# A change to a kernel

A Trainium2 kernel in Tile for eight cores. Each change is traced through the code before it is run; then its result is given, and at the end why.

## The inputs

From the reference program:

~~~python
kernel_name = 'mk_macaron_d1_jaxref_r4_713f3a'
~~~

The reference program's inputs, by name, type and shape, before any split over the cores:

~~~text
L0_attn_x: bfloat16 [8, 512, 256]
L0_attn_Wqkv: bfloat16 [4, 768, 256]
L0_attn_bqkv: bfloat16 [4, 768]
L0_attn_Wo: bfloat16 [4, 256, 256]
L0_attn_bo: bfloat16 [4, 256]
L0_ffn_Wc: bfloat16 [256, 32, 4]
L0_ffn_bc: bfloat16 [32, 4]
L0_ffn_W1: bfloat16 [32, 4, 256, 32]
L0_ffn_b1: bfloat16 [32, 4, 32]
L0_ffn_W2: bfloat16 [32, 4, 256, 32]
L0_ffn_b2: bfloat16 [32, 4, 256]
~~~

## The kernel

This version passes the check below.

~~~python
from contextlib import ExitStack
from concourse import mybir
from concourse.masks import make_identity
from concourse.libnrt import PhysicalAddress, logical_to_physical_core_id
from concourse.replica_groups import get_dma_mask_from_physical
CH = ("core_a", "core_b", "hbm")
BF = mybir.dt.bfloat16
F32 = mybir.dt.float32
ALU = mybir.AluOpType
ACTF = mybir.ActivationFunctionType
AX = mybir.AxisListType
ENG = mybir.EngineType
def input_shard_spec():
    return {
        "L0_attn_x": (CH, None, None),
        "L0_ffn_W1": (CH, None, None, None),
        "L0_ffn_W2": (CH, None, None, None),
        "L0_attn_Wqkv": (("core_a", "core_b"), "hbm", None),
        "L0_attn_Wo": (("core_a", "core_b"), "hbm", None),
    }
def kernel(tc, ins, outs):
    nc = tc.nc
    x = ins["L0_attn_x"]
    out = outs[0]
    with (
        tc.sbuf_pool(name="per", bufs=1) as per,
        tc.sbuf_pool(name="wk", bufs=2) as wk,
        tc.psum_pool(name="ps", bufs=1) as ps,
    ):
        turn = {"A": 0, "B": 0}
        ring = {"A": ("S", "T"), "B": ("Q", "C", "K", "C")}
        nbuf = {"S": 2, "T": 2, "C": 2, "Q": 1, "K": 1}
        def bank(tag, dt=F32, shape=None):
            shape = shape or ([128, 512] if dt == F32 else [128, 1024])
            if tag in turn:
                r = ring[tag]
                t = r[turn[tag] % len(r)]
                turn[tag] += 1
                tag = t
            return ps.tile(shape, dt, name="bk" + tag, tag=tag, bufs=nbuf[tag])
        pid = nc.sync.partition_id()
        w1s = per.tile([128, 16, 64], BF, name="w1s")
        xb = per.tile([128, 4, 256], BF, name="xb")
        wc = per.tile([128, 2, 128], BF, name="wc")
        w2s = per.tile([128, 4, 8, 32], BF, name="w2s")
        tieL = per.tile([128, 128], BF, name="tieL")
        was = per.tile([128, 4, 256], BF, name="was")
        b1 = per.tile([128, 128], BF, name="b1")
        b2 = per.tile([128, 256], BF, name="b2")
        bqkv = per.tile([128, 768], BF, name="bqkv")
        bo = per.tile([128, 256], BF, name="bo")
        nc.vector.memset(tieL[:], 0.0)
        nc.vector.memset(tieL[0:3, :], 1.0)
        nc.vector.memset(bqkv[:], 0.0)
        with tc.manual_schedule(engines={ENG.SP, ENG.Activation}):
            nc.sync.dma_start(out=w1s[:], in_=ins["L0_ffn_W1"][:, :, :, :].rearrange("e s (p h) f -> p (e s) (h f)", h=2))
            nc.scalar.dma_start(out=xb[:], in_=x[0].rearrange("(k p) d -> p k d", p=128))
            nc.sync.dma_start(out=wc[:], in_=ins["L0_ffn_Wc"][:, :, :].rearrange("(h p) e s -> p h (e s)", p=128))
            nc.scalar.dma_start(out=w2s[:].rearrange("p e q f -> p e (q f)"), in_=ins["L0_ffn_W2"][:, :, :, :].rearrange("e s (p q) f -> (s p) e (q f)", q=8))
            nc.sync.dma_start(out=tieL[0:1, :], in_=ins["L0_ffn_bc"][:, :].rearrange("e s -> (e s)").unsqueeze(0))
            nc.sync.dma_start(out=bqkv[0:4, :], in_=ins["L0_attn_bqkv"][:, :])
            nc.sync.dma_start(out=b1[:], in_=ins["L0_ffn_b1"][:, :, :].rearrange("e s f -> e (s f)").unsqueeze(0).to_broadcast([4, 32, 128]))
            nc.sync.dma_start(out=b2[:], in_=ins["L0_ffn_b2"][:, :, :].rearrange("e s d -> (e s) d"))
        order = tc.manual_schedule(engines={ENG.PE, ENG.DVE, ENG.Activation, ENG.Pool})
        order.__enter__()
        W1 = per.tile([128, 8, 1024], BF, name="W1")
        W2 = [per.tile([128, 8, 512], BF, name=f"W2{h}") for h in range(2)]
        WQ = per.tile([128, 8, 768], BF, name="WQ")
        WO = per.tile([128, 8, 256], BF, name="WO")
        ident = per.tile([128, 128], BF, name="ident")
        warm = per.tile([1, 1], F32, name="warm")
        nc.vector.memset(warm[:], 0.0)
        nc.scalar.activation(warm[:], warm[:], ACTF.Exp)
        mhalf = per.tile([128, 2], F32, name="mhalf")
        nc.vector.memset(mhalf[:], -0.5)
        tieF = per.tile([3, 32], F32, name="tieF")
        tieV = per.tile([3, 32], F32, name="tieV")
        tieH = per.tile([3, 32], BF, name="tieH")
        tieR = per.tile([128, 32], BF, name="tieR")
        masks = per.tile([128, 2], F32, name="masks")
        auxm = per.tile([128, 2], F32, name="auxm")
        ablk = per.tile([128, 32, 4, 16], BF, name="ablk")
        dmask = per.tile([128, 64], BF, name="dmask")
        bvD = per.tile([128, 2, 4, 128], BF, name="bvD")
        b2p = per.tile([128, 256], BF, name="b2p")
        bop = per.tile([128, 256], F32, name="bop")
        x1r = per.tile([128, 4, 256], F32, name="x1r")
        mpads = [per.tile([128, 2, 272], BF, name=f"mpad{j}") for j in range(4)]
        vps = [per.tile([128, 16, 17], BF, name=f"vp{j}") for j in range(4)]
        x1 = per.tile([128, 4, 256], F32, name="x1")
        x2 = per.tile([128, 4, 256], F32, name="x2")
        x1h = per.tile([128, 4, 256], BF, name="x1h")
        x1l = per.tile([128, 4, 256], BF, name="x1l")
        bof = per.tile([128, 256], F32, name="bof")
        ident2 = per.tile([128, 128], BF, name="ident2")
        xaT = per.tile([128, 2, 4, 128], BF, name="xaT")
        oTs = [per.tile([128, 2, 128], BF, name=f"oT{i}") for i in range(3)]
        oTp = per.tile([128, 2, 128, 4], BF, name="oTp")
        yTs = per.tile([128, 2, 128, 4], BF, name="yTs")
        ym = [per.tile([128, 256], BF, name=f"ym{j}") for j in range(4)]
        ys = [per.tile([128, 8, 256], BF, name=f"ys{j}") for j in range(4)]
        lns = {}
        def ln_t(v, k):
            st = wk.tile([128, 6], F32, name="st", tag="st", bufs=4)
            nc.vector.bn_stats(st[:], v)
            lns["t", k] = st
        def ln_pair(k, eps=1e-5):
            mv = wk.tile([128, 2, 2], F32, name="mvp", tag="mvp", bufs=2)
            for j in range(2):
                nc.vector.bn_aggr(mv[:, j], lns["t", k + j][:])
            ve = wk.tile([128, 2], F32, name="vep", tag="vep", bufs=2)
            nc.vector.tensor_scalar(ve[:], mv[:, :, 1], eps, None, ALU.add)
            rs = wk.tile([128, 2], F32, name="rsp", tag="rsp", bufs=2)
            nc.gpsimd.tensor_tensor(rs[:], ve[:], mhalf[:], ALU.pow)
            for j in range(2):
                lns["m", k + j], lns["r", k + j] = mv[:, j], rs[:, j:j + 1]
        def ln_a(v, o, k):
            nm = wk.tile([128, 1], F32, name="nm", tag="nm", bufs=4)
            nc.vector.scalar_tensor_tensor(nm[:], lns["m", k][:, 0:1], -1.0, lns["r", k], ALU.mult, ALU.mult)
            nc.scalar.activation(o, v, ACTF.Identity, bias=nm[:], scale=lns["r", k])
        def ln_p(v, o, k):
            nc.vector.tensor_scalar(o, v, lns["m", k][:, 0:1], lns["r", k], ALU.subtract, ALU.mult)
        def transposed(xn, k):
            pt = bank("S", BF, [128, 2, 128])
            for h in range(2):
                nc.tensor.transpose(pt[:, h, :], xn[:, k, h * 128:(h + 1) * 128], ident[:])
            return pt
        xn1 = wk.tile([128, 4, 256], BF, name="xn", tag="xn")
        make_identity(nc, ident[:])
        nc.gpsimd.iota(tieF[:], pattern=[[1, 32]], base=0, channel_multiplier=0, allow_small_or_imprecise_dtypes=True)
        nc.vector.memset(dmask[:], 0.0)
        for s in range(4):
            nc.vector.memset(dmask[32 * s:32 * s + 32, 16 * s:16 * s + 16], 1.0)
        nc.vector.tensor_scalar(ident2[:], ident[:], 2.0, None, ALU.mult)
        nc.vector.tensor_scalar(tieV[:], tieF[:], 1e-6 / 31.0, None, ALU.mult)
        nc.vector.tensor_copy(tieH[:], tieV[:])
        nc.vector.memset(tieR[:], 0.0)
        nc.vector.tensor_sub(tieR[0:3, :], tieV[:], tieH[:])
        nc.vector.tensor_copy(tieR[0:2, :], tieH[0:2, :])
        nc.vector.memset(tieR[0:1, :], 1.0)
        idv = ident[:].rearrange("p (r q c) -> p q r c", r=4, q=2)
        for q in range(2):
            nc.vector.tensor_reduce(masks[:, q:q + 1], idv[:, q], AX.XY, ALU.add)
            nc.vector.tensor_reduce(auxm[:, q:q + 1], idv[:, 1 - q, :, 0:1], AX.XY, ALU.add)
        for b in (1, 3):
            nc.gpsimd.memset(ablk[:, 8 * b:8 * b + 8], 0.0)
        w1m = per.tile([128, 4, 2, 4, 32], BF, name="w1m")
        nc.vector.tensor_copy(w1m[:].rearrange("p e h s f -> p e s h f"),
                              w1s[:].rearrange("p (e s) (h f) -> p e s h f", s=4, h=2))
        W1v = W1[:].rearrange("p r (e h q) -> p (r e) h q", e=4, h=2)
        WQv = WQ[:].rearrange("p r (c h q) -> p r c h q", c=3, h=2)
        WOv = WO[:].rearrange("p r (h q) -> p r h q", h=2)
        stack = ExitStack()
        cc = stack.enter_context(tc.collective(replica_groups=[list(range(8))],
                                               shared_outs=[W1[:], W2[0][:], W2[1][:], WQ[:], WO[:]], sems=5))
        def send(j, dst, src):
            inc = cc.remote_dma_broadcast_einops(dst[:], src, remote_sem=cc.sems[j], repeat="R p f -> S p R f")
            return lambda: cc.wait_inc(cc.sems[j], inc, acquire=[dst[:]])
        arrive = send(0, W1, w1m[:].rearrange("p a b c d -> p (a b c d)"))
        arrive()
        w2m = [per.tile([128, 4, 128], BF, name=f"w2m{h}") for h in range(2)]
        def flip_w2(h):
            nc.vector.transpose(out=w2m[h][:], in_=w2s[:, :, 4 * h:4 * h + 4, :].rearrange("p e q f -> p e (q f)"))
        ln_t(xb[:, 0, :], 0)
        ln_t(xb[:, 1, :], 1)
        ln_pair(0)
        ln_t(xb[:, 2, :], 2)
        ln_t(xb[:, 3, :], 3)
        ln_p(xb[:, 0, :], xn1[:, 0, :], 0)
        ln_pair(2)
        ln_p(xb[:, 1, :], xn1[:, 1, :], 1)
        flip_w2(0)
        ln_p(xb[:, 2, :], xn1[:, 2, :], 2)
        ln_p(xb[:, 3, :], xn1[:, 3, :], 3)
        flip_w2(1)
        def send_w2():
            waits = [send(1 + h, W2[h], w2m[h][:].rearrange("p a b -> p (a b)")) for h in range(2)]
            for w in waits:
                w()
            late = [(was[:, 0:3, :], ins["L0_attn_Wqkv"][0].rearrange("(c p) d -> p c d", p=128), was[0:1, 0, 0:1]),
                    (was[:, 3, :], ins["L0_attn_Wo"][0], was[0:1, 3, 0:1]),
                    (bo[:], ins["L0_attn_bo"][:, :].unsqueeze(0).to_broadcast([32, 4, 256]), bo[0:1, 0:1])]
            for d, i, t in late:
                nc.gpsimd.memset(t, 0.0)
            for d, i, t in late:
                nc.sync.dma_start(out=d, in_=i)
            nc.gpsimd.memset(bvD[:], 0.0)
            nc.gpsimd.tensor_copy(b2p[:].rearrange("p (c b) -> p b c", c=8), b2[:].rearrange("p (b c) -> p b c", c=8))
            for j in range(4):
                nc.gpsimd.memset(mpads[j][:], 0.0)
                nc.gpsimd.memset(vps[j][:], 1.0)
            nc.gpsimd.memset(oTp[:], 0.0)
            nc.gpsimd.memset(yTs[:], 0.0)
        def bias_constants():
            pb = bank("A", BF, [128, 2, 4])
            for j in range(2):
                nc.tensor.transpose(pb[:, j, :], bqkv[0:4, (4 + j) * 128:(5 + j) * 128], ident[0:4, 0:4])
            for i in range(4):
                nc.vector.tensor_copy(bvD[:, :, i, i::4], pb[:, 0:2, i:i + 1].to_broadcast([128, 2, 32]))
        def send_wa():
            nc.gpsimd.tensor_scalar(bo[:], bo[:], 0.25, 0.0, ALU.mult, ALU.add)
            pt = bank("A", BF)
            for c in range(4):
                for h in range(2):
                    nc.tensor.transpose(pt[:, (c * 2 + h) * 128:(c * 2 + h + 1) * 128],
                                        was[:, c, h * 128:(h + 1) * 128], ident[:])
            waits = []
            quarter = lambda o, i: nc.scalar.activation(o, i, ACTF.Identity, scale=0.25)
            for j, dst, a, b, copy in ((3, WQ, 0, 768, nc.vector.tensor_copy), (4, WO, 768, 1024, quarter)):
                wam = per.tile([128, b - a], BF, name=f"wam{j}")
                copy(wam[:], pt[:, a:b])
                waits.append(send(j, dst, wam[:]))
            for w in waits:
                w()
            stack.close()
        def fill(tag, n, cold=False):
            b = bank(tag)
            for _ in range(n):
                nc.tensor.matmul(b[:], ident[:], (bqkv[:, 0:512] if cold else W1[:, 0, 0:512]), start=True, stop=True)
        def ffn(src, dst, xn, pre=None, post=None):
            permT = wk.tile([128, 512], BF, name="permT", tag="permT")
            perm = wk.tile([128, 4, 128], BF, name="perm", tag="perm")
            G = wk.tile([128, 2, 128, 16], BF, name="G", tag="G", bufs=1)
            wb, gb, xnT, ib = {}, {}, {}, {}
            def turn(k):
                wb[k] = bank("C" if pre and k > 1 else "AB"[k // 2])
                pt = wb[k][:, 0:128].bitcast(BF)
                for h in range(2):
                    nc.tensor.transpose(pt[:, h * 128:(h + 1) * 128], xn[:, k, h * 128:(h + 1) * 128], ident[:])
                nc.tensor.matmul(wb[k][:, 128:256].rearrange("p (n t) -> p n t", t=32), tieL[:],
                                 tieR[:].unsqueeze(1).to_broadcast([128, 4, 32]), start=True, stop=False)
                xnT[k] = wk.tile([128, 2, 128], BF, name="xnT", tag="xnT", bufs=4)
                nc.scalar.copy(xnT[k][:].rearrange("p h t -> p (h t)"), pt)
            def logits(k):
                lg = wb[k][:, 128:256].rearrange("p (n t) -> p n t", t=32)
                for h in range(2):
                    nc.tensor.matmul(lg, wc[:, h, :], xnT[k][:, h, :], start=False, stop=(h == 1))
            def pick(*ks):
                mx = {k: wk.tile([128, 4], F32, name="mx", tag="mx", bufs=4) for k in ks}
                lg = {k: wb[k][:, 128:256].rearrange("p (n t) -> p n t", t=32) for k in ks}
                for k in ks:
                    nc.vector.tensor_reduce(mx[k][:], lg[k], AX.X, ALU.max)
                for k in ks:
                    nc.vector.tensor_tensor(permT[:, 128 * k:128 * k + 128].rearrange("p (n t) -> p n t", t=32), lg[k],
                                            mx[k][:].unsqueeze(2).to_broadcast([128, 4, 32]), ALU.is_equal)
            def choose(k):
                pp = wb[k][:, 256:320].bitcast(BF)
                nc.tensor.transpose(pp, permT[:, k * 128:(k + 1) * 128], ident[:])
                nc.scalar.copy(perm[:, k, :], pp)
            def gather_start(a, fills=0):
                if a not in gb:
                    gb[a] = [bank("AB"[a], shape=[128, 2, 2, 128]) for _ in range(4)]
                for _ in range(fills):
                    nc.tensor.matmul(gb[a][0][:].rearrange("p a b c -> p (a b c)"), ident[:], W1[:, 0, 0:512], start=True, stop=True)
            def gather(a):
                gather_start(a)
                for i in range(2):
                    k = 2 * a + i
                    for h in range(2):
                        for j in range(4):
                            nc.tensor.matmul(gb[a][j][:, i, h, :], xn[32 * j:32 * j + 32, k, h::2],
                                             perm[32 * j:32 * j + 32, k, :], start=True, stop=True)
            def spread(a, js=range(4)):
                for j in js:
                    o = G[:, :, :, 8 * a + j:8 * a + 8:4].rearrange("p h e k -> p k h e")
                    if j % 2:
                        nc.scalar.copy(o, gb[a][j][:])
                    else:
                        nc.vector.tensor_copy(o, gb[a][j][:])
            def bias():
                for b in range(4):
                    ib[b] = bank("A")
                    r = slice(32 * b, 32 * b + 32)
                    nc.tensor.matmul(ib[b][:], b1[r], ident[r, 40 * b:40 * b + 8].unsqueeze(2).to_broadcast([32, 8, 64]),
                                     start=True, stop=False)
            def inner(b):
                for e8 in range(8):
                    e = 8 * b + e8
                    for h in range(2):
                        nc.tensor.matmul(ib[b][:, e8 * 64:(e8 + 1) * 64], W1v[:, e, h, :],
                                         G[:, h, 4 * e:4 * e + 4, :].rearrange("p s n -> p (s n)"),
                                         start=False, stop=(h == 1 and e8 == 7))
                if b % 2:
                    iv = ib[b][:].rearrange("p (e s n) -> p e s n", e=8, s=4)
                    for s in range(4):
                        nc.scalar.activation(ablk[32 * s:32 * s + 32, 8 * b:8 * b + 8, s, :],
                                             iv[32 * s:32 * s + 32, :, s, :], ACTF.Relu)
                else:
                    nc.vector.scalar_tensor_tensor(ablk[:, 8 * b:8 * b + 8].rearrange("p e s n -> p e (s n)"),
                                                   ib[b][:].rearrange("p (e q) -> p e q", e=8), 0.0,
                                                   dmask[:].unsqueeze(1).to_broadcast([128, 8, 64]), ALU.max, ALU.mult)
            rpT = [wk.tile([128, 16, 128], BF, name=f"rpT{h}", tag=f"rpT{h}", bufs=1) for h in range(2)]
            rp, sb = {}, {}
            def outer(b, h, scalar, halves=False):
                rb = bank("A" if b > 1 else "B")
                for e8 in range(8):
                    e = 8 * b + e8
                    nc.tensor.matmul(rb[:, e8 * 64:(e8 + 1) * 64], W2[h][:, e // 4, (e % 4) * 128:(e % 4) * 128 + 128],
                                     ablk[:, e].rearrange("p s n -> p (s n)"), start=True, stop=True)
                f = nc.scalar.copy if scalar else nc.vector.tensor_copy
                o = rpT[h][:, :, 32 * b:32 * b + 32].rearrange("p n e -> p e n")
                i = rb[:].rearrange("p (e n) -> p e n", n=16)
                if not halves:
                    f(o, i)
                    return
                f(o[:, :, 0:8], i[:, :, 0:8])
                return lambda: f(o[:, :, 8:16], i[:, :, 8:16])
            def back(k, hs=(0, 1), tag=None):
                if k not in rp:
                    rp[k] = wk.tile([128, 4, 256], BF, name="rp", tag="rp", bufs=4)
                for h in hs:
                    tb = bank(tag or "AB"[k // 2], BF, [128, 512])
                    for j in range(4):
                        nc.tensor.transpose(tb[:, j * 128:(j + 1) * 128], rpT[h][:, 4 * k + j, :], ident[:])
                    scalar = k % 2 if len(hs) == 1 else h
                    cp = nc.scalar.copy if scalar else nc.vector.tensor_copy
                    cp(rp[k][:, :, 128 * h:128 * h + 128], tb[:].rearrange("p (j c) -> p j c", j=4))
            def scatter(k):
                sb[k] = bank("BBAA"[k] if pre else "TQCC"[k], shape=[128, 256])
                if not pre:
                    nc.tensor.matmul(sb[k][:].rearrange("p (c b) -> p c b", c=8), ident2[:], src[:, k, :].rearrange("p (b c) -> p c b", c=8),
                                     start=True, stop=False)
                nc.tensor.matmul(sb[k][:], permT[:, 128 * k:128 * k + 128], b2p[:], start=bool(pre), stop=False)
                for j in range(4):
                    n = 4 * k + j
                    nc.tensor.matmul(sb[k][32 * j:32 * j + 32, :], permT[:, 32 * n:32 * n + 32], rp[k][:, j, :],
                                     start=False, stop=True)
            def add(k):
                nc.vector.scalar_tensor_tensor(dst(k).rearrange("p (b c) -> p b c", c=8), sb[k][:].rearrange("p (c b) -> p b c", c=8), 0.5,
                                               src[:, k, :].rearrange("p (b c) -> p b c", c=8), ALU.mult, ALU.add)
            if pre:
                us, keep, refill = pre
                for k in range(2):
                    ln_t(us[k], k)
                keep(0)
                ln_pair(0)
                for k in range(2, 4):
                    ln_t(us[k], k)
                keep(1)
                ln_pair(2)
                for k in range(2):
                    ln_p(src[:, k, :], xn[:, k, :], k)
                    turn(k)
                for k in range(2, 4):
                    ln_p(src[:, k, :], xn[:, k, :], k)
                logits(0)
                logits(1)
                pick(0, 1)
                turn(2)
                turn(3)
                refill(1)
                choose(0)
                logits(2)
                choose(1)
                logits(3)
                pick(2, 3)
                gather(0)
                gather_start(1, 1)
                choose(2)
                choose(3)
                spread(0)
                gather_start(1, 1)
                gather(1)
                spread(1)
                bias()
                for b in range(4):
                    inner(b)
                rest = []
                for b in range(4):
                    for h in range(2):
                        rest.append(outer(b, h, h, b > 0))
                back(0, tag="B")
                for f in rest[2:4]:
                    f()
                scatter(0)
                add(0)
                for f in rest[4:6]:
                    f()
                back(1, tag="B")
                for f in rest[6:8]:
                    f()
                scatter(1)
                add(1)
                for k in (2, 3):
                    back(k)
                    scatter(k)
                    add(k)
                return
            turn(0)
            turn(1)
            fill("K", 2, True)
            logits(0)
            logits(1)
            pick(0, 1)
            turn(2)
            turn(3)
            fill("K", 2, True)
            choose(0)
            choose(1)
            logits(2)
            logits(3)
            pick(2, 3)
            send_w2()
            gather(0)
            choose(2)
            choose(3)
            spread(0)
            gather(1)
            spread(1)
            bias()
            for b in range(4):
                inner(b)
            bias_constants()
            for b in range(4):
                outer(b, 0, b % 2)
            for k in range(4):
                back(k, (0,))
            send_wa()
            for b in range(4):
                outer(b, 1, 1 - b % 2)
            for k in range(2):
                back(k, (1,))
            scatter(0)
            for k in range(2, 4):
                back(k, (1,))
            scatter(1)
            post(0, sb)
            for k in range(2, 4):
                scatter(k)
            post(2, sb)
        xna = wk.tile([128, 4, 256], BF, name="xn", tag="xn")
        def natural(v):
            return v.rearrange("p (b c) -> p b c", c=8)
        def keep1(k, sb):
            nc.scalar.activation(natural(x1[:, k, :]), sb[k][:].rearrange("p (c b) -> p b c", c=8), ACTF.Identity, scale=0.5)
        late = []
        def before_attention(k0, sb):
            for k in (k0, k0 + 1):
                ln_t(sb[k][:], k)
            ln_pair(k0, 4e-5)
            if k0 == 0:
                keep1(0, sb)
                keep1(1, sb)
                return
            fill("K", 4)
            def turn_a(m, copy):
                pt = transposed(xna, m)
                copy(xaT[:, :, :, 32 * m:32 * m + 32].rearrange("p h i m -> p h m i"),
                     pt[:].rearrange("p h (m i) -> p h m i", i=4))
                if m == 0:
                    fill("K", 1)
            def norm_a(k, f):
                f(sb[k][:].rearrange("p (c b) -> p b c", c=8), natural(xna[:, k, :]), k)
            norm_a(1, ln_a)
            norm_a(0, ln_p)
            turn_a(0, nc.scalar.copy)
            norm_a(3, ln_a)
            norm_a(2, ln_p)
            turn_a(1, nc.vector.tensor_copy)
            turn_a(2, nc.vector.tensor_copy)
            turn_a(3, nc.scalar.copy)
            late.extend(lambda k=k: keep1(k, sb) for k in (2, 3))
        ffn(xb, None, xn1, post=before_attention)
        def split(k):
            v = slice(k, k + 2)
            nc.gpsimd.tensor_copy(x1h[:, v], x1[:, v])
            nc.gpsimd.tensor_tensor(x1r[:, v], x1[:, v], x1h[:, v], ALU.subtract)
        split(0)
        qkb, vbs, q0s, kxs, q2s, pTs, obs, s1, s2, mts, os_, kps = ({} for _ in range(12))
        def kq(i):
            if i:
                b = bank("Q", shape=[128, 4, 128])
                qk = [b[:, g, :] for g in range(4)]
            else:
                b = [bank("T", shape=[128, 2, 128]) for _ in range(2)]
                qk = [b[g // 2][:, g % 2, :] for g in range(4)]
            for g in range(4):
                if g < 2:
                    nc.tensor.matmul(qk[g], bqkv[:, g * 128:(g + 1) * 128], ident[:, i:i + 1].to_broadcast([128, 128]),
                                     start=True, stop=False)
                for h in range(2):
                    nc.tensor.matmul(qk[g], WQv[:, 2 * i + g // 3, g % 3, h, :], xaT[:, h, i, :],
                                     start=(g >= 2 and h == 0), stop=(h == 1))
            qkb[i] = b
        def kq_out(i):
            qk = qkb[i]
            q0 = wk.tile([128, 2, 2, 128], BF, name="q0", tag="q0", bufs=4)
            kx = wk.tile([128, 2, 2, 128], BF, name="kx", tag="kx", bufs=4)
            q0s[i], kxs[i] = q0, kx
            if i == 0:
                kp = wk.tile([128, 2, 128], BF, name="kp", tag="kp", bufs=1)
                nc.scalar.copy(kp[:], qk[1][:])
                kps[0] = kp[:]
                for u in range(2):
                    nc.gpsimd.tensor_scalar(kx[:, u], kps[0], masks[:, u:u + 1], auxm[:, u:u + 1], ALU.mult, ALU.add)
                    nc.vector.tensor_scalar(q0[:, u], qk[0][:], masks[:, u:u + 1], None, ALU.mult)
                return
            c = wk.tile([128, 4, 128], BF, name="qkc", tag="qkc", bufs=4)
            nc.scalar.copy(c[:], qk[:])
            kps[i] = c[:, 2:4]
            for u in range(2):
                if i == 1:
                    nc.vector.tensor_scalar(q0[:, u], c[:, 0:2], masks[:, u:u + 1], None, ALU.mult)
                else:
                    nc.gpsimd.tensor_scalar(q0[:, u], c[:, 0:2], masks[:, u:u + 1], 0.0, ALU.mult, ALU.add)
                nc.gpsimd.tensor_scalar(kx[:, u], c[:, 2:4], masks[:, u:u + 1], auxm[:, u:u + 1], ALU.mult, ALU.add)
        def val(i, fills=0):
            b = bank("K")
            vbs[i] = b[:, 0:256]
            for _ in range(fills):
                nc.tensor.matmul(b[:], ident[:], W1[:, 0, 0:512], start=True, stop=True)
            for h in range(2):
                nc.tensor.matmul(vbs[i].rearrange("p (c e) -> p c e", c=2), xaT[:, h, i, :], WQv[:, 2 * i + 1, 1:3, h, :],
                                 start=(h == 0), stop=(h == 1))
        def bias_row(cs):
            if 0 in cs:
                vbs["b"] = bank("K", shape=[128, 256])
            b = vbs["b"]
            for c in cs:
                for h in range(2):
                    nc.tensor.matmul(b[:].rearrange("p (c e) -> p c e", c=2), bvD[:, h, c, :], WOv[:, 2 * c:2 * c + 2, h, :],
                                     start=(c == 0 and h == 0), stop=(c == 3 and h == 1))
            if 3 in cs:
                nc.scalar.copy(bof[:], b[:])
        def val_out(i):
            nc.scalar.copy(vps[i][:, :, 0:16], vbs[i].rearrange("p (h e) -> p h e", e=16))
        def scores(f, w, g, v, tag="T", mid=None):
            one, two = [], []
            if 0 <= f < 4:
                s1[f, w] = [bank("S") for _ in range(2)]
                one = [(s1[f, w][r], 2 * w + r, q0s[f], kps[f].unsqueeze(1).to_broadcast([128, 2, 2, 128])) for r in range(2)]
            if 0 <= g < 4:
                s2[g, v] = [bank(tag) for _ in range(2)]
                two = [(s2[g, v][r], 2 * v + r, kxs[g], q2s[g]) for r in range(2)]
            for n, jobs in enumerate(list(zip(one, two)) if one and two else [[j] for j in one] if mid else [one + two]):
                if n and mid:
                    mid()
                for b in range(2):
                    for u in range(2):
                        sl = (b * 2 + u) * 128
                        for sb, r, lhs, rhs in jobs:
                            p = slice(32 * r, 32 * r + 32)
                            nc.tensor.matmul(sb[:, sl:sl + 128], lhs[p, u, b, :], rhs[p, u, b, :], start=True, stop=True)
        def first_out(i, w, r2):
            r = 2 * w + r2
            nc.vector.tensor_reduce(mpads[i][:, :, 32 * r + 16:32 * r + 16 + 129:128].rearrange("p u b -> p b u"),
                                    s1[i, w][r2][:].rearrange("p (b u k) -> p b u k", b=2, u=2), AX.X, ALU.max, negate=True)
        def shift_start(i, fills=0):
            b = bank("C")
            for _ in range(fills):
                nc.tensor.matmul(b[:], ident[:], W1[:, 0, 0:512], start=True, stop=True)
            mts[i] = b[:, 0:256].bitcast(BF)
        def shift(i):
            if i not in mts:
                shift_start(i)
            for u in range(2):
                for b in range(2):
                    nc.tensor.transpose(mts[i][:, (u * 2 + b) * 128:(u * 2 + b + 1) * 128],
                                        mpads[i][:, u, 16 * u + b * 128:16 * u + b * 128 + 128], ident[:])
        def shift_out(i):
            q2 = wk.tile([128, 2, 2, 128], BF, name="q2", tag="q2")
            nc.vector.tensor_tensor(q2[:].rearrange("p u b t -> p (u b t)"), mts[i], q0s[i][:].rearrange("p u b t -> p (u b t)"), ALU.add)
            q2s[i] = q2
        def second_out(i, w):
            for r2 in range(2):
                pT = wk.tile([128, 512], BF, name="pT", tag="pT", bufs=16)
                nc.scalar.activation(pT[:], s2[i, w][r2][:], ACTF.Exp, scale=0.25)
                pTs[i, 2 * w + r2] = pT
        def weigh_start(i, tag="C", fills=0):
            b = bank(tag)
            for _ in range(fills):
                nc.tensor.matmul(b[:], ident[:], W1[:, 0, 0:512], start=True, stop=True)
            obs[i] = b[:, 0:272].rearrange("p (h e) -> p h e", e=17)
        def weigh(i, w, tag="C"):
            if i not in obs or (i == 3 and w):
                weigh_start(i, tag)
            for r in (2 * w, 2 * w + 1):
                for b in range(2):
                    for u in range(2):
                        sl = (b * 2 + u) * 128
                        hd = 8 * b + 2 * r + u
                        nc.tensor.matmul(obs[i][:, hd, :], pTs[i, r][:, sl:sl + 128], vps[i][:, hd, :], start=True, stop=True)
        def weigh_out(i):
            ob = obs[i]
            rc = wk.tile([128, 16], F32, name="rc", tag="rc")
            nc.vector.reciprocal(rc[:], ob[:, :, 16])
            o = wk.tile([128, 16, 16], BF, name="o", tag="o")
            nc.vector.tensor_tensor(o[:], ob[:, :, 0:16], rc[:].unsqueeze(2).to_broadcast([128, 16, 16]), ALU.mult)
            os_[i] = o
        def weigh_half(w):
            ob = obs[3].rearrange("p (b w x) e -> p b w x e", b=2, w=2)[:, :, w]
            rc = wk.tile([128, 2, 4], F32, name="rch", tag="rch")
            nc.vector.reciprocal(rc[:], ob[:, :, :, 16])
            if w == 0:
                os_[3] = wk.tile([128, 16, 16], BF, name="o", tag="o")
            nc.vector.tensor_tensor(os_[3][:].rearrange("p (b w x) e -> p b w x e", b=2, w=2)[:, :, w], ob[:, :, :, 0:16],
                                    rc[:].unsqueeze(3).to_broadcast([128, 2, 4, 16]), ALU.mult)
        def turn_o(i, tag="C"):
            ot = bank(tag, BF, [128, 2, 128])
            for h in range(2):
                nc.tensor.transpose(ot[:, h, :], os_[i][:, 8 * h:8 * h + 8, :].rearrange("p a b -> p (a b)"), ident[:])
            nc.scalar.copy(oTp[:, :, :, 3] if i == 3 else oTs[i][:], ot[:])
        ubs = []
        ubanks = []
        def project_start(t):
            b = bank(t, shape=[128, 2, 256])
            ubs.extend(b[:, j, :] for j in range(2))
            ubanks.append(b)
        def warm_up(n):
            for _ in range(n):
                nc.tensor.matmul(ubanks[-1][:].rearrange("p a b -> p (a b)"), ident[:], W1[:, 0, 0:512], start=True, stop=True)
        def project_more(u, parts):
            b = ubanks[u]
            for p in parts:
                nc.tensor.matmul(b[:], ident[:], (x1h, x1l)[p][:, 2 * u:2 * u + 2], start=(p == 0), stop=False)
        def project(i, tag, copy, fills=0):
            b = bank(tag)
            for _ in range(fills):
                nc.tensor.matmul(b[:], ident[:], W1[:, 0, 0:512], start=True, stop=True)
            z = b[:, 0:256].rearrange("p (c m) -> p c m", c=2)
            for c in range(2):
                for h in range(2):
                    nc.tensor.matmul(z[:, c, :], WOv[:, 2 * i + c, h, :], oTs[i][:, h, :], start=(h == 0), stop=(h == 1))
            copy(yTs[:, :, :, i], z)
        def unpermute(ks):
            for k in ks:
                for c in range(2):
                    nc.tensor.matmul(ubs[k][:, 128 * c:128 * c + 128],
                                     yTs[:, c, 32 * k:32 * k + 32, :].rearrange("p a b -> p (a b)"), ident[:],
                                     start=False, stop=(c == 1 and k % 2 == 1))
        def project_last(ks):
            for k in ks:
                for h in range(2):
                    nc.tensor.matmul(ubs[k].rearrange("p (c e) -> p c e", c=2),
                                     oTp[:, h, 32 * k:32 * k + 32, :].rearrange("p a b -> p (a b)"),
                                     WOv[:, 6:8, h, :], start=False, stop=False)
        def at(f, i, *a):
            if 0 <= i < 4:
                f(i, *a)
        kq(0)
        kq_out(0)
        for f in late:
            f()
        kq(1)
        scores(0, 0, 9, 1)
        first_out(0, 0, 0)
        first_out(0, 0, 1)
        kq_out(1)
        val(0)
        val_out(0)
        bias_row((0, 1))
        scores(0, 1, 9, 0)
        kq(2)
        first_out(0, 1, 0)
        first_out(0, 1, 1)
        kq_out(2)
        for f in range(1, 4):
            scores(f, 0, f - 2, 1)
            first_out(f, 0, 0)
            shift(f - 1)
            shift_out(f - 1)
            first_out(f, 0, 1)
            at(second_out, f - 2, 1)
            if f == 1:
                kq(3)
                split(2)
            if f == 2:
                val(1)
                val_out(1)
                project_start("Q")
            if f == 3:
                val(3)
                val_out(3)
            scores(f, 1, f - 1, 0, mid=(lambda: project_more(0, (f - 2,))) if f > 1 else None)
            if f == 2:
                val(2)
            first_out(f, 1, 0)
            first_out(f, 1, 1)
            second_out(f - 1, 0)
            if f == 1:
                kq_out(3)
                bias_row((2, 3))
                nc.gpsimd.tensor_tensor(bop[:], bof[:], bo[:], ALU.add)
                for k in range(4):
                    nc.gpsimd.tensor_tensor(x1l[:, k], x1r[:, k], bop[:], ALU.add)
            if f == 2:
                val_out(2)
        for w in range(2):
            weigh(0, w, "K")
        shift_start(3, 1)
        scores(9, 0, 2, 1)
        second_out(2, 1)
        shift(3)
        weigh_out(0)
        shift_out(3)
        weigh_start(1, "C", 2)
        scores(9, 0, 3, 0, "S")
        second_out(3, 0)
        weigh(1, 0)
        weigh(1, 1)
        weigh_out(1)
        scores(9, 0, 3, 1)
        second_out(3, 1)
        weigh(2, 0)
        weigh(2, 1)
        weigh_out(2)
        turn_o(0)
        turn_o(1, "S")
        weigh(3, 0, "S")
        weigh_half(0)
        project_start("K")
        project_more(1, (0,))
        weigh(3, 1, "T")
        weigh_half(1)
        turn_o(2)
        project(0, "S", nc.vector.tensor_copy)
        project(1, "T", nc.scalar.copy)
        turn_o(3)
        project(2, "C", nc.vector.tensor_copy)
        project_more(1, (1,))
        project_last((0, 1))
        unpermute((0, 1))
        project_last((2, 3))
        unpermute((2, 3))
        idle = bank("S")
        def refill(n):
            for _ in range(n):
                nc.tensor.matmul(idle[:], ident[:], W1[:, 0, 0:512], start=True, stop=True)
        refill(6)
        def keep(j):
            nc.scalar.activation(x2[:, 2 * j:2 * j + 2], ubanks[j][:], ACTF.Identity)
        ov = out[:, :, :].rearrange("r (k p) d -> p r k d", p=128)
        with tc.collective(replica_groups=[list(range(8))], shared_outs=[t[:] for t in ys], sems=4) as cc:
            xn2 = wk.tile([128, 4, 256], BF, name="xn", tag="xn")
            ffn(x2, lambda k: ym[k][:], xn2, pre=(ubs, keep, refill))
            order.__exit__(None, None, None)
            cc.wait_entry_barrier(synchronizes=[t[:] for t in ys])
            for j in range(4):
                for arm in tc.SwitchCoreId([ENG.Pool], n=128):
                    rank = arm.logical % 8
                    phys = [logical_to_physical_core_id(arm.logical - rank + r, arm.node_id_4) for r in range(8)]
                    mask = [get_dma_mask_from_physical(p, phys[0]) for p in phys]
                    if rank:
                        pa = PhysicalAddress.from_phys(phys[0])
                        cc.remote_dma(ys[j][:, rank, :], ym[j][:], remote_sem=cc.sems[j], pid=pa.pnc, routing_id=pa.rid,
                                      dma_engine_mask=mask[rank])
                    else:
                        cc.wait_inc(cc.sems[j], sum(m.bit_count() for m in mask[1:]), acquire=[ys[j][:]])
            with tc.If(pid == 0):
                for j in range(4):
                    nc.sync.dma_start(out=ov[:, 0, j, :], in_=ym[j][:])
                    nc.sync.dma_start(out=ov[:, 1:8, j, :], in_=ys[j][:, 1:8, :])
~~~

## The check

Each version is built for the chip and then run in the instruction-level simulator with its race detector on. The run must end, and the outputs must be finite and agree with the reference within bounds. A version can fail by a data race, a semaphore race, a deadlock, NaN or inf, wrong values, a read of memory that it has not written, or a refusal by the build. The simulator fills memory that was never written with NaN and refuses most reads of bytes that still belong to an earlier tile. Tile gives a tile its slot at its first write; tiles of one tag take their slots in the order in which the code first writes them, while other ready work may be reordered; a deadlock over slots is found when the kernel is built.

## Change 1, to the kernel above

~~~diff
--- before.py
+++ after.py
@@ -27,15 +27,15 @@
         tc.sbuf_pool(name="wk", bufs=2) as wk,
         tc.psum_pool(name="ps", bufs=1) as ps,
     ):
-        turn = {"A": 0, "B": 0}
+        turn_of = {"A": 0, "B": 0}
         ring = {"A": ("S", "T"), "B": ("Q", "C", "K", "C")}
         nbuf = {"S": 2, "T": 2, "C": 2, "Q": 1, "K": 1}
         def bank(tag, dt=F32, shape=None):
             shape = shape or ([128, 512] if dt == F32 else [128, 1024])
-            if tag in turn:
+            if tag in turn_of:
                 r = ring[tag]
-                t = r[turn[tag] % len(r)]
-                turn[tag] += 1
+                t = r[turn_of[tag] % len(r)]
+                turn_of[tag] += 1
                 tag = t
             return ps.tile(shape, dt, name="bk" + tag, tag=tag, bufs=nbuf[tag])
         pid = nc.sync.partition_id()
@@ -158,6 +158,10 @@
             return lambda: cc.wait_inc(cc.sems[j], inc, acquire=[dst[:]])
         arrive = send(0, W1, w1m[:].rearrange("p a b c d -> p (a b c d)"))
         arrive()
+        for d, i, t in [(was[:, 0:3, :], ins["L0_attn_Wqkv"][0].rearrange("(c p) d -> p c d", p=128), was[0:1, 0, 0:1]),
+                        (was[:, 3, :], ins["L0_attn_Wo"][0], was[0:1, 3, 0:1])]:
+            nc.gpsimd.memset(t, 0.0)
+            nc.sync.dma_start(out=d, in_=i)
         w2m = [per.tile([128, 4, 128], BF, name=f"w2m{h}") for h in range(2)]
         def flip_w2(h):
             nc.vector.transpose(out=w2m[h][:], in_=w2s[:, :, 4 * h:4 * h + 4, :].rearrange("p e q f -> p e (q f)"))
@@ -177,13 +181,8 @@
             waits = [send(1 + h, W2[h], w2m[h][:].rearrange("p a b -> p (a b)")) for h in range(2)]
             for w in waits:
                 w()
-            late = [(was[:, 0:3, :], ins["L0_attn_Wqkv"][0].rearrange("(c p) d -> p c d", p=128), was[0:1, 0, 0:1]),
-                    (was[:, 3, :], ins["L0_attn_Wo"][0], was[0:1, 3, 0:1]),
-                    (bo[:], ins["L0_attn_bo"][:, :].unsqueeze(0).to_broadcast([32, 4, 256]), bo[0:1, 0:1])]
-            for d, i, t in late:
-                nc.gpsimd.memset(t, 0.0)
-            for d, i, t in late:
-                nc.sync.dma_start(out=d, in_=i)
+            nc.gpsimd.memset(bo[0:1, 0:1], 0.0)
+            nc.sync.dma_start(out=bo[:], in_=ins["L0_attn_bo"][:, :].unsqueeze(0).to_broadcast([32, 4, 256]))
             nc.gpsimd.memset(bvD[:], 0.0)
             nc.gpsimd.tensor_copy(b2p[:].rearrange("p (c b) -> p b c", c=8), b2[:].rearrange("p (b c) -> p b c", c=8))
             for j in range(4):
@@ -198,8 +197,7 @@
             for i in range(4):
                 nc.vector.tensor_copy(bvD[:, :, i, i::4], pb[:, 0:2, i:i + 1].to_broadcast([128, 2, 32]))
         def send_wa():
-            nc.gpsimd.tensor_scalar(bo[:], bo[:], 0.25, 0.0, ALU.mult, ALU.add)
-            pt = bank("A", BF)
+            pt = bank("B", BF)
             for c in range(4):
                 for h in range(2):
                     nc.tensor.transpose(pt[:, (c * 2 + h) * 128:(c * 2 + h + 1) * 128],
@@ -213,6 +211,7 @@
             for w in waits:
                 w()
             stack.close()
+            nc.gpsimd.tensor_scalar(bo[:], bo[:], 0.25, 0.0, ALU.mult, ALU.add)
         def fill(tag, n, cold=False):
             b = bank(tag)
             for _ in range(n):
@@ -330,6 +329,7 @@
                                                src[:, k, :].rearrange("p (b c) -> p b c", c=8), ALU.mult, ALU.add)
             if pre:
                 us, keep, refill = pre
+                turn_of["A"] = turn_of["B"] = 0
                 for k in range(2):
                     ln_t(us[k], k)
                 keep(0)
@@ -408,26 +408,24 @@
             gather(1)
             spread(1)
             bias()
+            send_wa()
             for b in range(4):
                 inner(b)
-            bias_constants()
             for b in range(4):
                 outer(b, 0, b % 2)
-            for k in range(4):
-                back(k, (0,))
-            send_wa()
             for b in range(4):
                 outer(b, 1, 1 - b % 2)
-            for k in range(2):
-                back(k, (1,))
+            back(0, tag="A")
+            back(1, tag="A")
             scatter(0)
-            for k in range(2, 4):
-                back(k, (1,))
+            back(2, tag="A")
             scatter(1)
             post(0, sb)
-            for k in range(2, 4):
-                scatter(k)
+            back(3, tag="A")
+            scatter(2)
+            scatter(3)
             post(2, sb)
+            bias_constants()
         xna = wk.tile([128, 4, 256], BF, name="xn", tag="xn")
         def natural(v):
             return v.rearrange("p (b c) -> p b c", c=8)
~~~

### Trace

1. The diff in order.
   - Rename: `turn` becomes `turn_of` at kernel level and inside `bank`.
   - After `arrive()`: two Pool memsets of one element of `was`, and the two sync DMAs that fill `was`.
   - `send_w2`: the `late` list goes; only the `bo` memset and DMA remain.
   - `send_wa`: `pt` comes from `bank("B", BF)`, and the `bo` scaling moves behind `stack.close()`.
   - `if pre:` resets both ring counters to 0.
   - First `ffn` tail: `send_wa()` moves between `bias()` and `inner`; the half-wise `back` calls become full `back(k, tag="A")` calls; `bias_constants()` goes last.

2. Rename. `ffn` defines its own `def turn(k)`, which shadowed the dictionary, so the reset needs another name. `turn_of["A"] = turn_of["B"] = 0` is an item assignment on a closed-over object, so no local name is created. `bank` reads the same object. The only indexing uses were the three in `bank`, and all are renamed.

3. Early `was` load. Who writes `was` before the transposes in `send_wa`? `was[:, 0:3, :]` and `was[:, 3, :]` together cover all four blocks. Each memset is traced before its DMA on the same element, so the tracked write-after-write orders them. The second memset touches block 3 only, which the first DMA does not write. The loop names `d, i, t` hide nothing that is used later. The kernel-level `late = []` is a separate name from the removed local list.

4. `bo`. The order is memset of `bo[0:1, 0:1]`, DMA of all 128 rows, then the in-place Pool scaling by 0.25, now after both waits. The reader is `nc.gpsimd.tensor_tensor(bop[:], bof[:], bo[:], ALU.add)` in the attention loop, long after `ffn` returns. Scaling happens once, before that read.

5. Ring counts in the first `ffn`, because slots decide a deadlock.
   - A: turn(0) S, turn(1) T; gather(0) S,T,S,T; bias S,T,S,T. That is ten.
   - B: turn(2) Q, turn(3) C; gather(1) K,C,Q,C. That is six.
   - `send_wa` takes B number 6, which is K.

   K has one slot. Its previous tile is `gb[1][0]`, read by `spread(1)` with j = 0 on DVE, traced before `send_wa`. So PE waits only for an earlier DVE copy. The bf16 `[128, 1024]` tile is 2048 bytes, one bank.

6. Does `send_wa` disturb the open groups of `bias()`? The four `ib` tiles sit in both S and both T slots; `pt` is in K. A transpose clears has_written bits of its own bank only, as the Trainium skill's PSUM page states, so the bias partial sums keep their bits. `inner` then adds with `start=False` as before.

7. Engine order around `send_wa`. PE transposes need `was` and `ident`; DVE copies columns 0:768 and ACT scales 768:1024 into separate `wam3` and `wam4`. The Pool sends wait on those copies, then on arrivals. Could a core's sends depend on work that waits for its own Pool? `inner` and `outer` run on PE, DVE and ACT and need W1 and W2, whose waits are already passed on Pool. The `ablk` memsets on Pool are far earlier. Every core reaches its sends without a peer's WQ or WO, so no cross-core circle appears. W1 being read after `stack.close()` is covered by its own earlier `acquire=[dst[:]]`.

8. Outer products. (0,0) B7 = C; (1,0) B8 = Q; (2,0) A10 = S; (3,0) A11 = T; (0,1) B9 = C; (1,1) B10 = K; (2,1) A12 = S; (3,1) A13 = T. K here waits for the DVE and ACT reads of `pt`, which precede. All `inner` matmuls come before, so the S and T slots free through earlier evacuations. Both `rpT` halves are filled completely before `back(0, tag="A")`.

9. New tail, slot by slot. back(0): S, T. back(1): S, T. scatter(0): `"TQCC"[0]` = T, pinned until `norm_a(0)` inside `post(2, sb)`. back(2): S, T. scatter(1): Q. back(3): S, T. scatter(2) and scatter(3): C, C.

   Does back(3) wait on the pinned `sb[0]`? T has two slots. `sb[0]` holds one; the other goes to back(2)'s second tile and is freed by its ACT copy (h = 1). That copy precedes the `keep1` activations of `post(0)` on ACT, and those need scatter(0) and scatter(1), earlier on PE. Slots are taken from a free pool, not in strict alternation, so back(3) gets that freed one. Strict alternation would have handed it the slot of `sb[0]` and closed a cycle; the free-pool allocation closes this suspicion.

10. Data for the scatters. scatter(k) reads `rp[k]`, and back(k) precedes scatter(k) for each k: 0 and 1 before scatter(0), 2 before scatter(1), 3 before scatter(2). `rp` has four buffers and four tiles. With two halves, `scalar = h`, so half 0 is copied by DVE and half 1 by ACT; both write disjoint columns. `post(0, sb)` reads `sb[0]` and `sb[1]`, both written.

11. `bias_constants()` last: A22 = S. S served the four `transposed` tiles in `post(2)`; each is copied by an earlier DVE or ACT instruction. `bvD` was zeroed by Pool in `send_w2`, and its strided copies precede `bias_row((0, 1))` in program order. `bqkv` was loaded at the start. `was` and `pt` do not touch it.

12. Reset before the second `ffn`. Old counts there: A had 2+4+4+1+2+2+1+2+2 = 20, phase 0. B had 6+2+2+2+2 = 14, phase 2, that is K,C,Q,C. New: A phase 0, the same; B phase 0, Q,C,K,C. Only Q and K exchange roles, and both have one slot.

    `ubanks[0]` is Q and `ubanks[1]` is K. The first B tile `gb[1][0]` now lands in Q, read last by `ln_t` and `keep(0)`, both traced before. The third lands in K, after `keep(1)`. No PE cycle.

13. Deferred evacuations in the second `ffn`. outer (0,0) Q, (0,1) C, (1,0) K, (1,1) C; back(0) Q, C; scatter(0) K; back(1) C, Q; scatter(1) C. K is held by outer(1,0) until `rest[2]`, which is called before `scatter(0)`. back(0)'s C takes the slot of outer(0,1), which is fully copied. back(1)'s C can take back(0)'s freed C slot or the one released by `rest[3]`. scatter(1)'s C is likewise free. `idle` is an S tile last written by `refill(1)`, before `gather(0)` needs its S slots; A's phase is unchanged.

14. Weighing. No operand changes engine illegally: Pool touches only SBUF, and DVE and ACT read `pt`. No read precedes its writer, and semaphores 3 and 4 still have one send and one wait each. The riskiest new access is back(3)'s T tile beside the pinned `sb[0]`; the ACT copy of back(2)'s second half frees its slot. The forecast is a pass, with a slot deadlock there as the remaining risk.

Verdict before the run: it passes the check (chance of passing: 86 in 100).

### Result

The version passed the check.

## Why change 1 passed

A near version deadlocked:

~~~text
concourse.bass_interp.DeadlockException: Deadlock detected!
Tile bkC_1308 (needed by I-1312, InstMatmult from kernel.py::253) is waiting for a slot of tag 'C' of pool 'ps' (bufs=2); all of that tag's slots are held by bkC_1261, bkC_1267.
If the tiles on a line above must be live at the same time, raise bufs= for their tag or give some of them another tag.
Core 0, ins I-1313, InstMatmult from kernel.py::247 deadlocked waiting for instruction I-1312, InstMatmult from kernel.py::253 to start in instruction I-1313
Core 0, ins I-1314, InstTensorCopy from kernel.py::248 deadlocked waiting for instruction I-1313, InstMatmult from kernel.py::247 to complete in instruction I-1314
[cut]
~~~

From that version to this one:

~~~diff
--- before.py
+++ after.py
@@ -28,13 +28,13 @@
         tc.psum_pool(name="ps", bufs=1) as ps,
     ):
-        turn = {"A": 0, "B": 0}
+        turn_of = {"A": 0, "B": 0}
         ring = {"A": ("S", "T"), "B": ("Q", "C", "K", "C")}
         nbuf = {"S": 2, "T": 2, "C": 2, "Q": 1, "K": 1}
         def bank(tag, dt=F32, shape=None):
             shape = shape or ([128, 512] if dt == F32 else [128, 1024])
-            if tag in turn:
+            if tag in turn_of:
                 r = ring[tag]
-                t = r[turn[tag] % len(r)]
-                turn[tag] += 1
+                t = r[turn_of[tag] % len(r)]
+                turn_of[tag] += 1
                 tag = t
             return ps.tile(shape, dt, name="bk" + tag, tag=tag, bufs=nbuf[tag])
@@ -330,4 +330,5 @@
             if pre:
                 us, keep, refill = pre
+                turn_of["A"] = turn_of["B"] = 0
                 for k in range(2):
                     ln_t(us[k], k)
~~~

The place that could break most easily is `gather_start(1, 1)` in the second `ffn`. It first-writes `gb[1][0]` on PE before `choose(2)` and `choose(3)`. At that point `wb[2]` and `wb[3]`, taken by `bank("C" ...)`, hold both slots of tag C, and those two transposes and their copies must still come.

The rewritten first `ffn` draws 2 + 4 + 1 + 2 + 2 = 11 tiles from ring B. Without the reset the next draw is index 11, and 11 mod 4 = 3, which is C. So `gb[1]` would be C, Q, C, K, and its first matmul waits for a slot that only later PE work can free. PE keeps its written order under `manual_schedule`.

The near version's message fits: a C tile wanted by I-1312 while bkC_1261 and bkC_1267 hold both slots, with I-1313 and I-1314 behind it. Counted back from `if pre:`, which the diff puts at line 330, line 253 is the fill matmul of `gather_start`, and lines 247 and 248 are the transpose and the copy of `choose`. The two holders are then `wb[2]` and `wb[3]`, the only C tiles that the code still has to read at that point.

`turn_of["A"] = turn_of["B"] = 0` makes `gb[1]` Q, C, K, C. The fills touch only Q; the C tiles are first written in `gather(1)`, after both `choose` calls. The rename is needed because `def turn(k)` shadows the dictionary. Before change 1, 14 draws gave K first, which also avoided C. The rule comes from the code's order and the message.

On a chip. No chip run of this version is shown, and a pass in the simulator leaves that open.

The trace in hindsight. The forecast was right. Step 12 decided it: its old counts, 20 and 14, are right for the kernel before the change, and it puts `gb[1][0]` in Q. It never counted the 11 draws of the new first `ffn`, and never noted that `wb[2]` and `wb[3]` pin tag C, so "No PE cycle" was incompletely argued. Step 14 ranked `back(3)` riskiest instead.

False: step 2, "the three in `bank`" as indexing uses: two index, one is a membership test. Step 7, "waits are already passed on Pool": `wait_inc` executes nothing there; the later readers of W1 and W2 wait. For the same reason its "then on arrivals" is false: the Pool sends wait for the copies into `wam3` and `wam4`, and later accesses to WQ and WO wait for the arrivals.

The pass settles the slot doubt of step 9 for this schedule; nothing rested on left-out lines.

To carry over. When a change alters how many tiles a rotating tag counter hands out, recount its phase at the next user. Then check that a tile first written ahead of pending work on the same engine does not land on a tag whose slots that work must free.
